# A change to a kernel

A Trainium2 kernel in raw Bass. Each change is traced through the code before it is run; then its result is given, and at the end why.

## The inputs

The reference program's inputs, by name, type and shape:

~~~text
x: float32 [8, 56, 256]
ctx_512: float32 [8, 1500, 64]
L0_xattn_Wq: float32 [2048, 256]
L0_xattn_w_kc_q: float32 [16, 128, 192]
L0_xattn_w_kc_kv: float32 [16, 128, 64]
L0_xattn_W_qr: float32 [16, 192, 64]
L0_xattn_W_kr: float32 [16, 64, 64]
L0_xattn_Wo: float32 [256, 2048]
L0_ffn_W1: float32 [7, 256, 256]
L0_ffn_Wg: float32 [7, 256, 256]
L0_ffn_W2: float32 [7, 256, 256]
L0_ffn_Ws1: float32 [256, 256]
L0_ffn_Wsg: float32 [256, 256]
L0_ffn_Ws2: float32 [256, 256]
L0_ffn_gate_w: float32 [256, 7]
L0_ffn_gate_b: float32 [7]
L0_ffn_biases: float32 [7]
~~~

## The kernel

This version passes the check below. Parts that the changes do not touch are left out, as marked.

~~~python
from contextlib import ExitStack
import numpy as np
import concourse.bass as bass
from concourse import mybir
F32 = mybir.dt.float32
F16 = mybir.dt.float16
ALU = mybir.AluOpType
ACT = mybir.ActivationFunctionType
X_AXIS = mybir.AxisListType.X
BATCH, SEQ, DM = 8, 56, 256
KEYS, DC = 1500, 64
HEADS, DK, DCQ, RANK = 16, 128, 192, 64
PAIRS = HEADS // 2
TOK = BATCH * SEQ
HALF = PAIRS * SEQ
ROWS = 2 * HALF
KP, KT_N = 125, 12
STEPS = 2 * KT_N
RT = ROWS // 128
MXQ = 3
MXC = KEYS // MXQ
CHUNKS = RT * MXQ
RING = 12
TT, TP = 4, 112
EXPERTS, ROUTED, TOP_K, HID = 8, 7, 3, 256
LN_EPS = 1e-5
TAIL_AFTER = 3
QS = 16.0
WS, HS = 64.0, 16.0
EW = 3 * 2 * HID
W_PARTS = 3
FIRST_ORDER = [0, 4, 1, 5, 2, 6, 3]
POOL_TILES = [0, 1, 2, 4, 6, 8, 10]
DVE_TILES = [t for t in range(KT_N) if t not in POOL_TILES]
POOL_ADDS, DVE_ADDS = 2 * (len(POOL_TILES) - 1), 2 * (len(DVE_TILES) - 1)
def max_chunks_at(k):
    return [c for c in range(CHUNKS) if 3 + c * 17 // CHUNKS == k]
def high_at(c):
    return (7, 9, 12) if c < 7 else (6, 8, 10)
def low_at(c):
    return (9, 21, 23) if c < 7 else (9, 12, 14)
def adds_after(tiles, t, j):
    i = max(tiles.index(t), 1)
    return 2 * (i - 1) + j + 1
def build(nc, x, ctx, wqr, wkr, kcq, wq, kckv, wo, w_exp, gate_w, gate_b, biases, before, cos, sin, out):
    es = ExitStack()
    with es:
        def sb(name, shape, dt=F32):
            return es.enter_context(nc.sbuf_tensor(name, shape, dt))
        def sem(name):
            return es.enter_context(nc.semaphore(name))
# ... lines 52 to 55 left out
        V = [sb(f"V{i}", [KP, KT_N, DC]) for i in range(2)]
        roped = sb("roped", [KP, KT_N, DC])
        rot = sb("rot", [KP, KT_N, DC])
        K_split = sb("K_split", [KP, KT_N, 2 * DC], F16)
        kv = sb("kv", [128, BATCH, KT_N * DC])
        cs = sb("cs", [KP, 2, KT_N * DC])
        W = sb("W", [128, 12288])
        Wq = W[:, 0:4096].rearrange("p (h d) -> p h d", h=HEADS)
        Kcq = W[0:96, 4096:8192].rearrange("p (h c k) -> p h c k", h=HEADS, c=2)
# ... lines 65 to 69 left out
        G = sb("G", [128, 11776])
        Wqr = G[:, 0:1536].rearrange("p (n q) -> p n q", n=PAIRS)
        Wkr = G[:, 1536:2560].rearrange("p (n c) -> p n c", n=PAIRS)
        Kckv = G[:, 2560:3584].rearrange("p (h c) -> p h c", h=HEADS)
# ... lines 74 to 77 left out
        A3 = G[:, 9728:11776].rearrange("p (n c k) -> p n c k", n=PAIRS, c=2)
# ... lines 79 to 93 left out
        VF = sb("VF", [128, PAIRS, DM])
# ... lines 95 to 103 left out
        ident = sb("ident", [128, 128])
# ... lines 105 to 118 left out
        gate = {name: kvf[0:TP, 4100 + 16 * i:4114 + 16 * i].rearrange("p (i e) -> p i e", i=2)
                for i, name in enumerate(("logit", "shifted", "exp", "prob", "biased", "rank", "picked"))}
        gate1 = {name: kvf[0:TP, 4300 + 4 * i:4302 + 4 * i] for i, name in enumerate(("max", "sum", "rsum", "wsum", "rwsum"))}
        weight = kvf[0:TP, 4400:4428].rearrange("p (i e) -> p i e", i=TT)
        above, equal = (kvf[0:TP, 4500 + 100 * i:4598 + 100 * i].rearrange("p (i e f) -> p i e f", i=2, e=ROUTED) for i in range(2))
        banks = [es.enter_context(nc.psum_tensor(f"bank{i}", [128, 512], F32)) for i in range(8)]
        MX, ST, PV, AUX = banks[0:2], banks[2:5], banks[5], banks[6:8]
        in_x, in_fold1, in_fold2, in_wq, in_vfold, in_kv0, in_kvs, in_cs, in_gate, in_experts = (
            sem("in_" + n) for n in ("x", "fold1", "fold2", "wq", "vfold", "kv0", "kvs", "cs", "gate", "experts"))
        consts_ready, clear_ready = sem("consts_ready"), sem("clear_ready")
        pool_seq, dve_seq = sem("pool_seq"), sem("dve_seq")
        var_ready, std_ready, xn_ready, xt_made, xt_act, xt_dve = (
            sem(n) for n in ("var_ready", "std_ready", "xn_ready", "xt_made", "xt_act", "xt_dve"))
        fold_made, fold_act, fold_dve, q_made, q0_hi_ready, q0_lo_ready, q_copied, q_staged, q_lo_staged, q_spread, vf_made, vf_ready = (
            sem(n) for n in ("fold_made", "fold_act", "fold_dve", "q_made", "q0_hi_ready", "q0_lo_ready", "q_copied", "q_staged",
                             "q_lo_staged", "q_spread", "vf_made", "vf_ready"))
        rope_ready, k_hi_ready, k_lo_ready, kt_made, kt_ready, k_hi1_copied, v_copied = (
            sem(n) for n in ("rope_ready", "k_hi_ready", "k_lo_ready", "kt_made", "kt_ready", "k_hi1_copied", "v_copied"))
        mx_made, mx_read, mx_whole, mx16_ready, m_made, m_ready = (
            sem(n) for n in ("mx_made", "mx_read", "mx_whole", "mx16_ready", "m_made", "m_ready"))
        st_made, exp_done, pv_done, ctx_saved, dve_added, pool_added = (
            sem(n) for n in ("st_made", "exp_done", "pv_done", "ctx_saved", "dve_added", "pool_added"))
# ... lines 141 to 147 left out
        def batches(eng, body):
            body(0, 0)
            with eng.Fori(0, 2) as n:
                body(n, 1)
                body(n, 2)
            for b in (5, 6, 7):
                body(0, b)
        def first(n, c):
            return c == 0
        def has_next(n, c):
            return c < 7
        def has_rope(n, c):
            return c < 6
        @block.sync
        def _(sp):
            sp.dma_start(Wqr, wqr).then_inc(in_fold1, 16)
            sp.wait_ge(clear_ready, 1)
            for j in range(2):
                sp.dma_start(Wkr[64 * j:64 * j + 64, :, 64 * j:64 * j + 64], wkr[64 * j:64 * j + 64]).then_inc(in_fold1, 16)
            sp.dma_start(x_sb[:], x.rearrange("(i p) d -> p i d", p=TP)).then_inc(in_x, 16)
            sp.dma_start(Kcq, kcq).then_inc(in_fold2, 16)
            sp.dma_start(kv[0:KP, 0, :], ctx[0].rearrange("(p t) c -> p (t c)", p=KP)).then_inc(in_kv0, 16)
            sp.dma_start(cs[:, 0, :], cos).then_inc(in_cs, 16)
            sp.dma_start(cs[:, 1, :], sin).then_inc(in_cs, 16)
            sp.dma_start(Wq, wq.rearrange("(h k) d -> k h d", k=DK)).then_inc(in_wq, 16)
            sp.dma_start(Kckv, kckv).then_inc(in_vfold, 16)
            sp.dma_start(WoT, wo).then_inc(in_vfold, 16)
            for b in range(1, BATCH):
                sp.dma_start(kv[0:KP, b, :], ctx[b].rearrange("(p t) c -> p (t c)", p=KP)).then_inc(in_kvs, 16)
            sp.dma_start(gw[:], gate_w).then_inc(in_gate, 16)
            sp.dma_start(gb[:], gate_b).then_inc(in_gate, 16)
            sp.dma_start(bi[:], biases).then_inc(in_gate, 16)
            sp.dma_start(bef[:], before).then_inc(in_gate, 16)
            def copy_v(n, c):
                b = 2 * n + c
                sp.wait_ge(rope_ready, b + 1)
                if c >= 2:
                    sp.wait_ge(pv_done, KT_N * (b - 1))
                sp.dma_start(V[c % 2][:], roped[:]).then_inc(v_copied, 16)
            def copy_k(n, c):
                b = 2 * n + c
                sp.wait_ge(kt_ready, 2 * (b + 1))
                sp.dma_start(K_hi1[c % 2][0:64], K_both[c % 2][0:64]).then_inc(k_hi1_copied, 16)
            def load_expert(n, c):
                b = 2 * n + c
                if c >= 1:
                    sp.wait_ge(w_lo_ready, W_PARTS * b)
                sp.dma_start(raw_w, w_exp[bass.ds(b, 1)].rearrange("e p n -> (e p) n")).then_inc(in_experts, 16)
            copy_v(0, 0)
            copy_k(0, 0)
            Qh, Ql = (q[:, ROWS:].rearrange("p (b j n) -> p b j n", b=BATCH - 1, j=2) for q in (Q_hi, Q_lo))
            Sh, Sl = (q[:, HALF:].rearrange("p (b n) -> p b n", b=BATCH - 1) for q in (stage_hi, stage_lo))
            sp.wait_ge(q_staged, PAIRS)
            for j in range(2):
                for to in range(2):
                    sp.dma_start(Qh[64 * to:64 * to + 64, :, j], Sh[64 * j:64 * j + 64]).then_inc(q_spread, 16)
            sp.wait_ge(q_lo_staged, PAIRS)
            for j in range(2):
                sp.dma_start(Ql[0:64, :, j], Sl[64 * j:64 * j + 64]).then_inc(q_spread, 16)
            sp.wait_ge(q_spread, 6 * 16)
            sp.wait_ge(vf_ready, PAIRS)
            def normaliser(n, c):
                b = 2 * n + c
                sp.wait_ge(sum_saved, b + 1)
                for j in range(2):
                    sp.dma_start(sums_thin[64 * j:64 * j + 64, :], sums[64 * j:64 * j + 1, :]).then_inc(sum_thin, 16)
                sp.wait_ge(recip_done, b + 1)
                for j in range(2):
                    sp.dma_start(recip_row[j:j + 1, :], recip_thin[64 * j:64 * j + 64, :]).then_inc(recip_rowed, 16)
                sp.wait_ge(recip_rowed, 32 * (b + 1))
                for j in range(2):
                    sp.dma_start(recip[64 * j:64 * j + 64, :],
                                 recip_row[j:j + 1, :].unsqueeze(1).to_broadcast([1, 64, HALF])).then_inc(recip_wide, 16)
            def body(n, c):
                if has_next(n, c):
                    copy_v(n, c + 1)
                load_expert(n, c)
                if has_next(n, c):
                    copy_k(n, c + 1)
                if not first(n, c):
                    normaliser(n, c - 1)
# ... lines 229 to 235 left out
        def _(pool):
            nc.gpsimd.memset(Wkr, 0.0).then_inc(clear_ready, 1)
            nc.gpsimd.memset(ident[:], 0.0)
            nc.gpsimd.memset(ident16[:], 0.0)
            nc.gpsimd.memset(ones[:], 1.0).then_inc(pool_seq, 1)
            pool.wait_ge(pool_seq, 1)
            for m in (ident, ident16):
                last = nc.gpsimd.affine_select(out=m[:], in_=m[:], compare_op=ALU.not_equal, fill=1.0, base=0,
                                               pattern=[[-1, 128]], channel_multiplier=1)
            last.then_inc(consts_ready, 1)
            pool.wait_ge(consts_ready, 1)
            for i in range(2):
                nc.gpsimd.memset(K_hi1[i][64:128], 0.0)
            nc.gpsimd.memset(Q_lo[64:128, :].bitcast(F32), 0.0).then_inc(clear_ready, 1)
            pool.wait_ge(clear_ready, 2)
            for i in range(2):
                last = nc.gpsimd.memset(K_hi1[i][64:65], -QS)
            last.then_inc(consts_ready, 1)
            pool.wait_ge(consts_ready, 2)
            def rope(n, c):
                b = 2 * n + c
                raw = kvf[0:KP, bass.ds(b * (KT_N * DC), KT_N * DC)].rearrange("p (t c) -> p t c", c=DC)
                cosv, sinv = (cs[:, i, :].rearrange("p (t c) -> p t c", c=DC) for i in range(2))
                if c >= 1:
                    pool.wait_ge(v_copied, 16 * b)
                    pool.wait_ge(k_lo_ready, b)
                nc.gpsimd.tensor_tensor(roped[:], raw, cosv, ALU.mult)
                h = DC // 2
                nc.gpsimd.tensor_tensor(rot[:, :, 0:h], raw[:, :, h:DC], sinv[:, :, 0:h], ALU.mult)
                nc.gpsimd.tensor_tensor(rot[:, :, h:DC], raw[:, :, 0:h], sinv[:, :, h:DC], ALU.mult).then_inc(pool_seq, 1)
                pool.wait_ge(pool_seq, 2 + b)
                nc.gpsimd.tensor_tensor(roped[:], roped[:], rot[:], ALU.add).then_inc(rope_ready, 1)
            def low(n, c):
                b = 2 * n + c
                pool.wait_ge(k_hi_ready, b + 1)
                nc.gpsimd.tensor_tensor(K_split[:, :, DC:2 * DC], roped[:], K_split[:, :, 0:DC], ALU.subtract)\
                    .then_inc(k_lo_ready, 1)
            def add(n, c, i, j):
                b = 2 * n + c
                t = POOL_TILES[i]
                pool.wait_ge(exp_done, STEPS * b + 2 * t + j + 1)
                to = acc_pool[c % 2][:, j, :]
                if i == 1:
                    a = Pr[:, (2 * POOL_TILES[0] + j) % RING, :]
                else:
                    a = to
                    pool.wait_ge(pool_added, POOL_ADDS * b + 2 * (i - 1) + j - 1)
                nc.gpsimd.tensor_tensor(to, a, Pr[:, (2 * t + j) % RING, :], ALU.add).then_inc(pool_added, 1)
            pool.wait_ge(in_cs, 32)
            pool.wait_ge(in_kv0, 16)
            rope(0, 0)
            low(0, 0)
            pool.wait_ge(in_kvs, 16 * (BATCH - 1))
            rope(0, 1)
            for p in range(PAIRS):
                pool.wait_ge(q_staged, p + 1)
                part = slice(SEQ * p, SEQ * p + SEQ)
                hi, lo, q = (v.rearrange("q (b n) -> q b n", b=BATCH)[:, 1:, part] for v in (stage_hi, stage_lo, stage_q))
                nc.gpsimd.tensor_tensor(lo, q, hi, ALU.subtract).then_inc(q_lo_staged, 1)
            low(0, 1)
            def body(n, c):
                for j in range(2):
                    add(n, c, 1, j)
                if has_rope(n, c):
                    rope(n, c + 2)
                for i in range(2, len(POOL_TILES)):
                    if i == len(POOL_TILES) - 1 and has_rope(n, c):
                        low(n, c + 2)
                    for j in range(2):
                        add(n, c, i, j)
            batches(pool, body)
        @block.scalar
        def _(act):
            def copy(to, of, **k):
                return nc.scalar.activation(to, of, ACT.Copy, **k)
            def k_hi(n, c):
                b = 2 * n + c
                act.wait_ge(rope_ready, b + 1)
                if c >= 1:
                    act.wait_ge(kt_made, 2 * b)
                copy(K_split[:, :, 0:DC], roped[:]).then_inc(k_hi_ready, 1)
            def kt(n, c, i):
                b = 2 * n + c
                act.wait_ge(kt_made, 2 * b + i + 1)
                of = AUX[i][:, :].bitcast(F16).rearrange("p (t k) -> p t k", k=128)[:, 0:6, 0:KP]
                copy(K_both[c % 2][:, 6 * i:6 * i + 6, :], of).then_inc(kt_ready, 1)
            def m_row(n, c, j):
                b = 2 * n + c
                act.wait_ge(m_made, 2 * b + j + 1)
                copy(Q_lo[64:65, bass.ds(b * ROWS + j * HALF, HALF)], AUX[j][64:65, 0:HALF]).then_inc(m_ready, 1)
            def w_high(n, c, i):
                b = 2 * n + c
                act.wait_ge(in_experts, 16 * (b + 1))
                part = EW // W_PARTS
                copy(W_hi_flat[:, bass.ds(b * EW + i * part, part)], raw_w[:, i * part:(i + 1) * part], scale=WS)\
                    .then_inc(w_hi_ready, 1)
            def save_ctx(n, c):
                b = 2 * n + c
                act.wait_ge(pv_done, KT_N * (b + 1))
                if c >= 1:
                    act.wait_ge(ctx_ready, b)
                copy(ctx_raw[:], PV[:, 0:HALF]).then_inc(ctx_saved, 1)
            def save_sums(n, c):
                b = 2 * n + c
                act.wait_ge(sum_made, b + 1)
                if c >= 1:
                    act.wait_ge(sum_thin, 32 * b)
                copy(sums[:], AUX[0][:, 0:HALF]).then_inc(sum_saved, 1)
            def norm(g):
                act.wait_ge(var_ready, g + 2)
                nc.scalar.activation(std[:, 2 * g:2 * g + 2], rstd[:, 2 * g:2 * g + 2], ACT.Sqrt).then_inc(std_ready, 1)
            def spread_x(g):
                act.wait_ge(xt_made, TT + g + 1)
                for to in (x_hi, xnT):
                    for i in range(2):
                        last = copy(to[:, :, TP * (2 * g + i):TP * (2 * g + i + 1)],
                                    banks[6][:, 2 * TP * i:2 * TP * (i + 1)].rearrange("p (c n) -> p c n", c=2))
                last.then_inc(xt_act, 1)
            def gate_exp(g):
                act.wait_ge(logits_shifted, g + 1)
                nc.scalar.activation(gate["exp"], gate["shifted"], ACT.Exp).then_inc(gexp_done, 1)
            fold_to = [lambda p: (A1[:, p], banks[p][0:96, 0:256]), lambda p: (A2T[:, p], banks[p][:, 0:128]),
                       lambda p: (A2[:, p], banks[p][:, 0:128]), lambda p: (A3T[:, p], banks[p][:, 0:256]),
                       lambda p: (A3[:, p], banks[p][:, 0:256])]
            for s in range(5):
                for p in range(0, PAIRS, 2):
                    act.wait_ge(fold_made, PAIRS * s + p + 1)
                    to, of = fold_to[s](p)
                    if len(to.shape) == 3:
                        of = of.rearrange("p (c n) -> p c n", c=2)
                    copy(to, of).then_inc(fold_act, 1)
                if s == 0:
                    act.wait_ge(var_ready, 1)
                    nc.scalar.activation(std[:], rstd[:], ACT.Sqrt).then_inc(std_ready, 1)
                    nc.scalar.preload_act_table(ACT.Exp)
                if s == 3:
                    k_hi(0, 0)
                if s == 4:
                    for i in range(2):
                        kt(0, 0, i)
                if s == 2:
                    for i in (0, 2):
                        act.wait_ge(xt_made, i + 1)
                        copy(xnT[:, :, TP * i:TP * i + TP], banks[i][:, 0:2 * TP].rearrange("p (c n) -> p c n", c=2))\
                            .then_inc(xt_act, 1)
            for p in range(PAIRS):
                act.wait_ge(q_made, p + 1)
                of = banks[2 + p % 6]
                for j in range(2):
                    for to in range(2):
                        last = copy(Q_hi[64 * to:64 * to + 64, HALF * j + SEQ * p:HALF * j + SEQ * p + SEQ],
                                    of[64 * j:64 * j + 64, 0:SEQ], scale=QS)
                last.then_inc(q0_hi_ready, 1)
                q, hi = (v.rearrange("q (b n) -> q b n", b=BATCH)[:, :, SEQ * p:SEQ * p + SEQ] for v in (stage_q, stage_hi))
                of = of[:, 0:TOK].rearrange("q (b s) -> q b s", b=BATCH)
                copy(q, of, scale=QS).then_inc(q_copied, 1)
                copy(hi[:, 1:], of[:, 1:], scale=QS).then_inc(q_staged, 1)
            k_hi(0, 1)
            for p in range(PAIRS):
                act.wait_ge(vf_made, p + 1)
                copy(VF[:, p], banks[2 + p % 4][:, 0:DM]).then_inc(vf_ready, 1)
            for j in range(2):
                m_row(0, 0, j)
            def body(n, c):
                b = 2 * n + c
                for k in range(STEPS):
                    act.wait_ge(st_made, STEPS * b + k + 1)
                    if not (first(n, c) and k < RING):
                        bb, kk = (b, k - RING) if k >= RING else (b - 1, k - RING + STEPS)
                        act.wait_ge(pv_done, KT_N * bb + kk // 2 + 1)
                        t, j = kk // 2, kk % 2
                        if t in POOL_TILES:
                            act.wait_ge(pool_added, POOL_ADDS * bb + adds_after(POOL_TILES, t, j))
                        else:
                            act.wait_ge(dve_added, DVE_ADDS * bb + adds_after(DVE_TILES, t, j))
                    nc.scalar.activation(Pr[:, k % RING, :], ST[k % 3][0:KP, 0:HALF], ACT.Exp, scale=1.0 / QS)\
                        .then_inc(exp_done, 1)
                    if k < 2 and has_next(n, c):
                        kt(n, c + 1, k)
                    if k == 2 and not first(n, c):
                        save_ctx(n, c - 1)
                    if k == 7 and not first(n, c):
                        save_sums(n, c - 1)
                    if k in high_at(c):
                        w_high(n, c, high_at(c).index(k))
                    if k == 13 and has_rope(n, c):
                        k_hi(n, c + 2)
                    if k in (21, 22) and has_next(n, c):
                        m_row(n, c + 1, k - 21)
                    if c == 7:
                        if k == 9:
                            norm(0)
                        if k == 14:
                            spread_x(0)
                        if k == 18:
                            gate_exp(0)
# ... lines 432 to 450 left out
        def _(dve):
            chain = [0]
            def link(ins):
                chain[0] += 1
                ins.then_inc(dve_seq, 1)
                dve.wait_ge(dve_seq, chain[0])
            def norm(tiles):
                lo, hi = tiles[0], tiles[-1] + 1
                for i in tiles:
                    last = nc.vector.bn_stats(stats[:, i, :], x_sb[:, i, :])
                link(last)
                for i in tiles:
                    last = nc.vector.bn_aggr(mv[:, i, :], stats[:, i, :])
                link(last)
                nc.vector.tensor_scalar(rstd[:, lo:hi], mv[:, lo:hi, 1], LN_EPS, None, ALU.add).then_inc(var_ready, 1)
            def normalise(tiles, k, xn):
                lo, hi = tiles[0], tiles[-1] + 1
                dve.wait_ge(std_ready, k + 1)
                link(nc.vector.reciprocal(rstd[:, lo:hi], std[:, lo:hi]))
                for i in tiles:
                    last = nc.vector.tensor_scalar(xn[:, i, :], x_sb[:, i, :], mv[:, i, 0:1], rstd[:, i:i + 1],
                                                   ALU.subtract, ALU.mult)
                last.then_inc(xn_ready, 1)
            fold_to = [lambda p: (A1[:, p], banks[p][0:96, 0:256]), lambda p: (A2T[:, p], banks[p][:, 0:128]),
                       lambda p: (A2[:, p], banks[p][:, 0:128]), lambda p: (A3T[:, p], banks[p][:, 0:256]),
                       lambda p: (A3[:, p], banks[p][:, 0:256])]
            for s in range(5):
                for p in range(1, PAIRS, 2):
                    dve.wait_ge(fold_made, PAIRS * s + p + 1)
                    to, of = fold_to[s](p)
                    if len(to.shape) == 3:
                        of = of.rearrange("p (c n) -> p c n", c=2)
                    nc.vector.tensor_copy(to, of).then_inc(fold_dve, 1)
                if s == 0:
                    dve.wait_ge(in_x, 16)
                    norm(range(TT))
                if s == 1:
                    normalise(range(TT), 0, xn1)
                if s == 2:
                    for i in (1, 3):
                        dve.wait_ge(xt_made, i + 1)
                        nc.vector.tensor_copy(xnT[:, :, TP * i:TP * i + TP],
                                              banks[i][:, 0:2 * TP].rearrange("p (c n) -> p c n", c=2)).then_inc(xt_dve, 1)
            def reduce_chunk(n, c, i, of=None):
                b = 2 * n + c
                dve.wait_ge(mx_made, CHUNKS * b + i + 1)
                r, q = divmod(i if of is None else of, MXQ)
                nc.vector.tensor_reduce(mx_part[:, r, q:q + 1], MX[(c + i) % 2][:, 0:MXC],
                                        X_AXIS, ALU.max).then_inc(mx_read, 1)
            def maxima(n, c):
                b = 2 * n + c
                dve.wait_ge(mx_read, CHUNKS * (b + 1))
                nc.vector.tensor_reduce(mx[:], mx_part[:], X_AXIS, ALU.max).then_inc(mx_whole, 1)
                dve.wait_ge(mx_whole, b + 1)
                nc.vector.tensor_scalar(mx16[:], mx[:], 1.0 / QS, None, ALU.mult).then_inc(mx16_ready, 1)
            def add(n, c, t, j):
                b = 2 * n + c
                i = DVE_TILES.index(t)
                if i == 0:
                    return
                dve.wait_ge(exp_done, STEPS * b + 2 * t + j + 1)
                to = acc_dve[c % 2][:, j, :]
                if i == 1:
                    a = Pr[:, (2 * DVE_TILES[0] + j) % RING, :]
                else:
                    a = to
                    dve.wait_ge(dve_added, DVE_ADDS * b + 2 * (i - 1) + j - 1)
                nc.vector.tensor_tensor(to, a, Pr[:, (2 * t + j) % RING, :], ALU.add).then_inc(dve_added, 1)
            def merge(n, c):
                b = 2 * n + c
                dve.wait_ge(pool_added, POOL_ADDS * (b + 1))
                dve.wait_ge(dve_added, DVE_ADDS * (b + 1))
                nc.vector.tensor_tensor(acc_dve[c % 2], acc_dve[c % 2], acc_pool[c % 2], ALU.add).then_inc(sum_merged, 1)
            def w_low(n, c, i):
                b = 2 * n + c
                dve.wait_ge(w_hi_ready, W_PARTS * b + i + 1)
                part = EW // W_PARTS
                at = bass.ds(b * EW + i * part, part)
                nc.vector.scalar_tensor_tensor(W_lo_flat[:, at], raw_w[:, i * part:(i + 1) * part], WS, W_hi_flat[:, at],
                                               ALU.mult, ALU.subtract).then_inc(w_lo_ready, 1)
            def reciprocals(n, c):
                b = 2 * n + c
                dve.wait_ge(sum_thin, 32 * (b + 1))
                nc.vector.reciprocal(recip_thin[:], sums_thin[:]).then_inc(recip_done, 1)
            def context(n, c):
                b = 2 * n + c
                dve.wait_ge(recip_wide, 32 * (b + 1))
                dve.wait_ge(ctx_saved, b + 1)
                at = SEQ * (c % 2)
                nc.vector.tensor_tensor(ctxT[:, :, at:at + SEQ], ctx_raw[:].rearrange("p (h s) -> p h s", h=PAIRS),
                                        recip[:].rearrange("p (h s) -> p h s", h=PAIRS), ALU.mult).then_inc(ctx_ready, 1)
            def residual(tile):
                dve.wait_ge(proj_made, tile + 1)
                at = x_flat[:, bass.ds(tile * DM, DM)]
                nc.vector.tensor_tensor(at, AUX[1][0:TP, 0:DM], at, ALU.add).then_inc(x1_ready, 1)
            def first_rows(i):
                for q in range(MXQ):
                    reduce_chunk(0, 0, MXQ * i + q, MXQ * FIRST_ORDER[i] + q)
# ... lines 549 to 587 left out
            def x_low(g):
                dve.wait_ge(xt_act, 2 + g + 1)
                for i in range(2):
                    part = slice(TP * (2 * g + i), TP * (2 * g + i + 1))
                    last = nc.vector.tensor_tensor(x_lo[:, :, part],
                                                   banks[6][:, 2 * TP * i:2 * TP * (i + 1)].rearrange("p (c n) -> p c n", c=2),
                                                   x_hi[:, :, part], ALU.subtract)
                last.then_inc(x_lo_ready, 1)
# ... lines 596 to 608 left out
            def body(n, c):
                for k in range(STEPS + 2):
                    if has_next(n, c):
                        for i in max_chunks_at(k):
                            reduce_chunk(n, c + 1, i)
                    if k >= 2 and (k - 2) // 2 in DVE_TILES:
                        add(n, c, (k - 2) // 2, k % 2)
                    if k == 10 and not first(n, c):
                        reciprocals(n, c - 1)
                    if k in low_at(c):
                        w_low(n, c, low_at(c).index(k))
                    if k == 15 and not first(n, c):
                        context(n, c - 1)
                    if k == 18 and c % 2 == 0 and not first(n, c):
                        residual(n + c // 2 - 1)
                    if k == 19 and has_next(n, c):
                        maxima(n, c + 1)
                    if c == 7:
                        if k == 6:
                            dve.wait_ge(x1_ready, 2)
                            norm((0, 1))
                        if k == 11:
                            normalise((0, 1), 1, xn2)
                        if k == 16:
                            x_low(0)
                        if k == 20:
                            gating(0)
                merge(n, c)
            batches(dve, body)
            for u in range(2 * EXPERTS):
# ... lines 639 to 645 left out
                nc.vector.tensor_tensor(h_lo[u % 2].rearrange("p c n -> p (c n)"), h_sb,
                                        h_hi[u % 2].rearrange("p c n -> p (c n)"), ALU.subtract).then_inc(h_lo_ready, 1)
                if u >= 1:
                    combine(u - 1)
# ... lines 650 to 660 left out
                    x_low(1)
                    gating(1)
            combine(2 * EXPERTS - 1)
        @block.tensor
        def _(pe):
            def folded(s, p):
                pe.wait_ge(fold_act if p % 2 == 0 else fold_dve, 4 * s + p // 2 + 1)
            pe.wait_ge(consts_ready, 1)
            pe.wait_ge(in_fold1, 48)
            for p in range(PAIRS):
                for c in range(2):
                    last = nc.tensor.matmul(banks[p][0:96, 128 * c:128 * c + 128], Wqr[:, p, 96 * c:96 * c + 96],
                                            Wkr[:, p, :], start=True, stop=True)
                last.then_inc(fold_made, 1)
            pe.wait_ge(in_fold2, 16)
            for p in range(PAIRS):
                folded(0, p)
                for c in range(2):
                    for j in range(2):
                        last = nc.tensor.matmul(banks[p][64 * j:64 * j + 64, 0:128], A1[:, p, c, 64 * j:64 * j + 64],
                                                Kcq[:, p + PAIRS * j, c, :], start=(c == 0), stop=(c == 1))
                last.then_inc(fold_made, 1)
            for p in range(PAIRS):
                folded(1, p)
                nc.tensor.transpose(banks[p][:, 0:128], A2T[:, p, :], ident[:]).then_inc(fold_made, 1)
            pe.wait_ge(xn_ready, 1)
            for i in range(TT):
# ... lines 688 to 706 left out
            def kt(n, c):
                b = 2 * n + c
                pe.wait_ge(k_lo_ready, b + 1)
                for t in range(KT_N):
                    to = AUX[t // 6][:, :].bitcast(F16)[:, 128 * (t % 6):128 * (t % 6) + KP]
                    last = nc.tensor.transpose(to, K_split[:, t, :], ident16[0:KP, 0:KP])
                    if t % 6 == 5:
                        last.then_inc(kt_made, 1)
            def max_chunk(n, c, i, of=None):
                b = 2 * n + c
                if i == 0:
                    pe.wait_ge(kt_ready, 2 * (b + 1))
                if not (c == 0 and i < 2):
                    pe.wait_ge(mx_read, CHUNKS * b + i - 1)
                r, q = divmod(i if of is None else of, MXQ)
                nc.tensor.matmul(MX[(c + i) % 2][:, 0:MXC], Q_hi[:, bass.ds(b * ROWS + 128 * r, 128)],
                                 K_both[c % 2][:, 4 * q:4 * q + 4, :].rearrange("p t k -> p (t k)"),
                                 start=True, stop=True).then_inc(mx_made, 1)
            def m_row(n, c):
                b = 2 * n + c
                pe.wait_ge(mx16_ready, b + 1)
                for j in range(2):
                    for r in range(RT):
                        lo, hi = max(128 * r, HALF * j), min(128 * r + 128, HALF * j + HALF)
                        if lo < hi:
                            last = nc.tensor.matmul(AUX[j][64:65, lo - HALF * j:hi - HALF * j], mx16[:, r:r + 1],
                                                    ident16[:, lo - 128 * r:hi - 128 * r], start=True, stop=True)
                    last.then_inc(m_made, 1)
            def pv(n, c, t):
                b = 2 * n + c
                pe.wait_ge(exp_done, STEPS * b + 2 * t + 2)
                if t == 0:
                    pe.wait_ge(v_copied, 16 * (b + 1))
                    if c >= 1:
                        pe.wait_ge(ctx_saved, b)
                for j in range(2):
                    last = nc.tensor.matmul(PV[64 * j:64 * j + 64, 0:HALF], V[c % 2][:, t, :], Pr[:, (2 * t + j) % RING, :],
                                            start=(t == 0), stop=(t == KT_N - 1))
                last.then_inc(pv_done, 1)
            def row_sums(n, c):
                b = 2 * n + c
                pe.wait_ge(sum_merged, b + 1)
                for j in range(2):
                    last = nc.tensor.matmul(AUX[0][64 * j:64 * j + 64, 0:HALF], ones[0:KP, :], acc_dve[c % 2][:, j, :],
                                            start=True, stop=True)
                last.then_inc(sum_made, 1)
            def project(n, c, parts):
                b = 2 * n + c
                if parts[0] == 0:
                    pe.wait_ge(ctx_ready, b + 1)
                for p in parts:
                    last = nc.tensor.matmul(AUX[1][0:TP, 0:DM], ctxT[:, p, :], VF[:, p, :], start=(p == 0), stop=(p == PAIRS - 1))
                if parts[-1] == PAIRS - 1:
                    last.then_inc(proj_made, 1)
            folded(4, 6)
            folded(4, 7)
            kt(0, 0)
            def first_rows(i, q):
                r = FIRST_ORDER[i]
                if q == 0:
                    heads = range(128 * r // SEQ, (128 * r + 127) // SEQ + 1)
                    pe.wait_ge(q0_hi_ready, max(h % PAIRS for h in heads) + 1)
                max_chunk(0, 0, MXQ * i + q, MXQ * r + q)
            for p in range(PAIRS):
                folded(4, p)
                if p in (4, 5):
                    pe.wait_ge(kt_ready, p - 3)
                if p >= 6:
                    pe.wait_ge(q_staged, p - 5)
                for c in range(2):
                    last = nc.tensor.matmul(banks[2 + p % 6][:, 0:TOK], A3[:, p, c, :], xnT[:, c, :],
                                            start=(c == 0), stop=(c == 1))
                    if p >= 3 and c == 0:
                        first_rows(p - 3, 0)
                last.then_inc(q_made, 1)
                if p >= 3:
                    first_rows(p - 3, 1)
                    first_rows(p - 3, 2)
            pe.wait_ge(in_vfold, 32)
            for p in range(PAIRS):
                if p < 4:
                    pe.wait_ge(q_staged, p + 1 + 6 * (p < 2))
                else:
                    pe.wait_ge(vf_ready, p - 3)
                for j in range(2):
                    last = nc.tensor.matmul(banks[2 + p % 4][64 * j:64 * j + 64, 0:DM], Kckv[:, p + PAIRS * j, :],
                                            WoT[:, p + PAIRS * j, :], start=True, stop=True)
                last.then_inc(vf_made, 1)
                if p >= 2:
                    first_rows(5 + (p - 2) // 3, (p - 2) % 3)
            pe.wait_ge(q_staged, 6)
            m_row(0, 0)
            pe.wait_ge(consts_ready, 2)
            pe.wait_ge(q0_lo_ready, PAIRS)
            pe.wait_ge(vf_ready, PAIRS)
            def transpose_x(g):
                pe.wait_ge(xn_ready, g + 2)
                for i in range(2):
                    for c in range(2):
                        last = nc.tensor.transpose(banks[6][:, TP * (2 * i + c):TP * (2 * i + c) + TP],
                                                   xn2[:, 2 * g + i, 128 * c:128 * c + 128], ident[0:TP, 0:TP])
                last.then_inc(xt_made, 1)
            def gate_logits(g):
                if g == 0:
                    pe.wait_ge(in_gate, 64)
                pe.wait_ge(xt_act, 2 + g + 1)
                pe.wait_ge(x1_ready, 3 + g)
                for i in range(2):
                    for c in range(2):
                        last = nc.tensor.matmul(banks[7][0:TP, 16 * i:16 * i + ROUTED],
                                                xnT[:, c, TP * (2 * g + i):TP * (2 * g + i + 1)], gw[:, c, :],
                                                start=(c == 0), stop=(c == 1))
                last.then_inc(gate_made, 1)
# ... lines 820 to 844 left out
            def body(n, c):
                b = 2 * n + c
                for k in range(STEPS):
                    t, j = divmod(k, 2)
                    rows = bass.ds(b * ROWS + HALF * j, HALF)
                    if k == 0:
                        pe.wait_ge(m_ready, 2 * (b + 1))
                        pe.wait_ge(k_hi1_copied, 16 * (b + 1))
                    if not (first(n, c) and k < 3):
                        pe.wait_ge(exp_done, STEPS * b + k - 2)
                    nc.tensor.matmul(ST[k % 3][0:KP, 0:HALF], K_both[c % 2][:, t, :], Q_hi[:, rows], start=True, stop=False)
                    nc.tensor.matmul(ST[k % 3][0:KP, 0:HALF], K_hi1[c % 2][:, t, :], Q_lo[:, rows], start=False, stop=True)\
                        .then_inc(st_made, 1)
                    if first(n, c) and k == 0:
                        pe.wait_ge(q_spread, 6 * 16)
                    if has_next(n, c):
                        if k == 0:
                            kt(n, c + 1)
                        for i in max_chunks_at(k)[:1]:
                            max_chunk(n, c + 1, i)
                    if k == 1 and not first(n, c):
                        pv(n, c - 1, KT_N - 1)
                    if j == 1 and t >= 1:
                        pv(n, c, t - 1)
                    if has_next(n, c):
                        for i in max_chunks_at(k)[1:]:
                            max_chunk(n, c + 1, i)
                    if k == 6 and not first(n, c):
                        if has_next(n, c):
                            pe.wait_ge(kt_ready, 2 * (b + 2))
                        row_sums(n, c - 1)
                    if k in (16, 17) and c % 2 == 0 and not first(n, c):
                        project(n, c - 1, range(4 * (k - 16), 4 * (k - 15)))
                    if c == 7 and k == 12:
                        pe.wait_ge(sum_saved, 7)
                        transpose_x(0)
                    if c == 7 and k == 17:
                        gate_logits(0)
                    if k == 21 and has_next(n, c):
                        if not first(n, c):
                            pe.wait_ge(sum_saved, b)
                        m_row(n, c + 1)
# ... lines 887 to 905 left out
def rotary_tables():
    inv_freq = np.float32(1.0) / np.float32(10000.0) ** (np.arange(0, DC, 2, dtype=np.float32) / np.float32(DC))
    angle = np.arange(KEYS, dtype=np.float32)[:, None] * inv_freq[None, :]
    sin, cos = (np.repeat(f(angle), 2, axis=-1).astype(np.float32) for f in (np.sin, np.cos))
    sin[:, :DC // 2] *= -1
    return [np.ascontiguousarray(a.reshape(KP, KT_N * DC)) for a in (cos, sin)]
def kernel(**inputs):
# ... lines 913 to 916 left out
    def by_pair(w):
        return lay(w.reshape(2, PAIRS, w.shape[1], w.shape[2]).transpose(0, 2, 1, 3).reshape(2 * w.shape[1], PAIRS, -1))
# ... lines 919 to 940 left out
    args = [nc.dram_tensor(f"in_{n}", v.shape, mybir.dt.from_np(v.dtype), kind="ExternalInput").ap() for n, v in arrays.items()]
    out = nc.dram_tensor("out", (TOK, DM), F32, kind="ExternalOutput").ap()
# ... lines 943 to 946 left out
~~~

## The check

Each version is built for the chip and then run in the instruction-level simulator with its race detector on. The run must end, and the outputs must be finite and agree with the reference within bounds. A version can fail by a data race, a semaphore race, a deadlock, NaN or inf, wrong values, a read of memory that it has not written, or a refusal by the build. The simulator fills memory that was never written with NaN and refuses most reads of bytes that still belong to an earlier tile.

## Change 1, to the kernel above

~~~diff
--- before.py
+++ after.py
@@ -19,11 +19,13 @@
 RT = ROWS // 128
 MXQ = 3
 MXC = KEYS // MXQ
+WARM_UP = 9
 CHUNKS = RT * MXQ
 RING = 12
 TT, TP = 4, 112
 EXPERTS, ROUTED, TOP_K, HID = 8, 7, 3, 256
 LN_EPS = 1e-5
+KT_AFTER = 2
 TAIL_AFTER = 3
 QS = 16.0
 WS, HS = 64.0, 16.0
@@ -123,15 +125,16 @@
         above, equal = (kvf[0:TP, 4500 + 100 * i:4598 + 100 * i].rearrange("p (i e f) -> p i e f", i=2, e=ROUTED) for i in range(2))
         banks = [es.enter_context(nc.psum_tensor(f"bank{i}", [128, 512], F32)) for i in range(8)]
         MX, ST, PV, AUX = banks[0:2], banks[2:5], banks[5], banks[6:8]
-        in_x, in_fold1, in_fold2, in_wq, in_vfold, in_kv0, in_kvs, in_cs, in_gate, in_experts = (
-            sem("in_" + n) for n in ("x", "fold1", "fold2", "wq", "vfold", "kv0", "kvs", "cs", "gate", "experts"))
+        VF_BANKS = [banks[i] for i in (4, 5, 2, 3)]
+        in_x, in_fold1, in_fold2, in_wq, in_vfold, in_kv0, in_kv1, in_kvs, in_cs, in_gate, in_experts = (
+            sem("in_" + n) for n in ("x", "fold1", "fold2", "wq", "vfold", "kv0", "kv1", "kvs", "cs", "gate", "experts"))
         consts_ready, clear_ready = sem("consts_ready"), sem("clear_ready")
         pool_seq, dve_seq = sem("pool_seq"), sem("dve_seq")
         var_ready, std_ready, xn_ready, xt_made, xt_act, xt_dve = (
             sem(n) for n in ("var_ready", "std_ready", "xn_ready", "xt_made", "xt_act", "xt_dve"))
-        fold_made, fold_act, fold_dve, q_made, q0_hi_ready, q0_lo_ready, q_copied, q_staged, q_lo_staged, q_spread, vf_made, vf_ready = (
+        fold_made, fold_act, fold_dve, q_made, q0_hi_ready, q0_lo_ready, q_copied, q_staged, q_lo_staged, q1_spread, q_spread, vf_made, vf_ready = (
             sem(n) for n in ("fold_made", "fold_act", "fold_dve", "q_made", "q0_hi_ready", "q0_lo_ready", "q_copied", "q_staged",
-                             "q_lo_staged", "q_spread", "vf_made", "vf_ready"))
+                             "q_lo_staged", "q1_spread", "q_spread", "vf_made", "vf_ready"))
         rope_ready, k_hi_ready, k_lo_ready, kt_made, kt_ready, k_hi1_copied, v_copied = (
             sem(n) for n in ("rope_ready", "k_hi_ready", "k_lo_ready", "kt_made", "kt_ready", "k_hi1_copied", "v_copied"))
         mx_made, mx_read, mx_whole, mx16_ready, m_made, m_ready = (
@@ -164,15 +167,16 @@
             sp.wait_ge(clear_ready, 1)
             for j in range(2):
                 sp.dma_start(Wkr[64 * j:64 * j + 64, :, 64 * j:64 * j + 64], wkr[64 * j:64 * j + 64]).then_inc(in_fold1, 16)
+            sp.dma_start(Kcq, kcq).then_inc(in_fold2, 16)
             sp.dma_start(x_sb[:], x.rearrange("(i p) d -> p i d", p=TP)).then_inc(in_x, 16)
-            sp.dma_start(Kcq, kcq).then_inc(in_fold2, 16)
+            sp.dma_start(Wq, wq.rearrange("(h k) d -> k h d", k=DK)).then_inc(in_wq, 16)
             sp.dma_start(kv[0:KP, 0, :], ctx[0].rearrange("(p t) c -> p (t c)", p=KP)).then_inc(in_kv0, 16)
             sp.dma_start(cs[:, 0, :], cos).then_inc(in_cs, 16)
             sp.dma_start(cs[:, 1, :], sin).then_inc(in_cs, 16)
-            sp.dma_start(Wq, wq.rearrange("(h k) d -> k h d", k=DK)).then_inc(in_wq, 16)
+            sp.dma_start(kv[0:KP, 1, :], ctx[1].rearrange("(p t) c -> p (t c)", p=KP)).then_inc(in_kv1, 16)
             sp.dma_start(Kckv, kckv).then_inc(in_vfold, 16)
             sp.dma_start(WoT, wo).then_inc(in_vfold, 16)
-            for b in range(1, BATCH):
+            for b in range(2, BATCH):
                 sp.dma_start(kv[0:KP, b, :], ctx[b].rearrange("(p t) c -> p (t c)", p=KP)).then_inc(in_kvs, 16)
             sp.dma_start(gw[:], gate_w).then_inc(in_gate, 16)
             sp.dma_start(gb[:], gate_b).then_inc(in_gate, 16)
@@ -198,12 +202,14 @@
             Qh, Ql = (q[:, ROWS:].rearrange("p (b j n) -> p b j n", b=BATCH - 1, j=2) for q in (Q_hi, Q_lo))
             Sh, Sl = (q[:, HALF:].rearrange("p (b n) -> p b n", b=BATCH - 1) for q in (stage_hi, stage_lo))
             sp.wait_ge(q_staged, PAIRS)
-            for j in range(2):
-                for to in range(2):
-                    sp.dma_start(Qh[64 * to:64 * to + 64, :, j], Sh[64 * j:64 * j + 64]).then_inc(q_spread, 16)
+            for of, spread in ((slice(0, 1), q1_spread), (slice(1, BATCH - 1), q_spread)):
+                for j in range(2):
+                    for to in range(2):
+                        sp.dma_start(Qh[64 * to:64 * to + 64, of, j], Sh[64 * j:64 * j + 64, of]).then_inc(spread, 16)
             sp.wait_ge(q_lo_staged, PAIRS)
             for j in range(2):
                 sp.dma_start(Ql[0:64, :, j], Sl[64 * j:64 * j + 64]).then_inc(q_spread, 16)
+            sp.wait_ge(q1_spread, 4 * 16)
             sp.wait_ge(q_spread, 6 * 16)
             sp.wait_ge(vf_ready, PAIRS)
             def normaliser(n, c):
@@ -256,14 +262,13 @@
                 b = 2 * n + c
                 raw = kvf[0:KP, bass.ds(b * (KT_N * DC), KT_N * DC)].rearrange("p (t c) -> p t c", c=DC)
                 cosv, sinv = (cs[:, i, :].rearrange("p (t c) -> p t c", c=DC) for i in range(2))
-                if c >= 1:
-                    pool.wait_ge(v_copied, 16 * b)
-                    pool.wait_ge(k_lo_ready, b)
+                pool.wait_ge(v_copied, 16 * b)
+                pool.wait_ge(k_lo_ready, b)
                 nc.gpsimd.tensor_tensor(roped[:], raw, cosv, ALU.mult)
                 h = DC // 2
                 nc.gpsimd.tensor_tensor(rot[:, :, 0:h], raw[:, :, h:DC], sinv[:, :, 0:h], ALU.mult)
                 nc.gpsimd.tensor_tensor(rot[:, :, h:DC], raw[:, :, 0:h], sinv[:, :, h:DC], ALU.mult).then_inc(pool_seq, 1)
-                pool.wait_ge(pool_seq, 2 + b)
+                pool.wait_ge(pool_seq, 1 + b)
                 nc.gpsimd.tensor_tensor(roped[:], roped[:], rot[:], ALU.add).then_inc(rope_ready, 1)
             def low(n, c):
                 b = 2 * n + c
@@ -282,10 +287,7 @@
                     pool.wait_ge(pool_added, POOL_ADDS * b + 2 * (i - 1) + j - 1)
                 nc.gpsimd.tensor_tensor(to, a, Pr[:, (2 * t + j) % RING, :], ALU.add).then_inc(pool_added, 1)
             pool.wait_ge(in_cs, 32)
-            pool.wait_ge(in_kv0, 16)
-            rope(0, 0)
-            low(0, 0)
-            pool.wait_ge(in_kvs, 16 * (BATCH - 1))
+            pool.wait_ge(in_kv1, 16)
             rope(0, 1)
             for p in range(PAIRS):
                 pool.wait_ge(q_staged, p + 1)
@@ -293,6 +295,7 @@
                 hi, lo, q = (v.rearrange("q (b n) -> q b n", b=BATCH)[:, 1:, part] for v in (stage_hi, stage_lo, stage_q))
                 nc.gpsimd.tensor_tensor(lo, q, hi, ALU.subtract).then_inc(q_lo_staged, 1)
             low(0, 1)
+            pool.wait_ge(in_kvs, 16 * (BATCH - 2))
             def body(n, c):
                 for j in range(2):
                     add(n, c, 1, j)
@@ -358,7 +361,7 @@
                        lambda p: (A2[:, p], banks[p][:, 0:128]), lambda p: (A3T[:, p], banks[p][:, 0:256]),
                        lambda p: (A3[:, p], banks[p][:, 0:256])]
             for s in range(5):
-                for p in range(0, PAIRS, 2):
+                for p in range(0, PAIRS, 2 if s < 4 else 1):
                     act.wait_ge(fold_made, PAIRS * s + p + 1)
                     to, of = fold_to[s](p)
                     if len(to.shape) == 3:
@@ -368,11 +371,8 @@
                     act.wait_ge(var_ready, 1)
                     nc.scalar.activation(std[:], rstd[:], ACT.Sqrt).then_inc(std_ready, 1)
                     nc.scalar.preload_act_table(ACT.Exp)
-                if s == 3:
+                if s == 4:
                     k_hi(0, 0)
-                if s == 4:
-                    for i in range(2):
-                        kt(0, 0, i)
                 if s == 2:
                     for i in (0, 2):
                         act.wait_ge(xt_made, i + 1)
@@ -390,10 +390,13 @@
                 of = of[:, 0:TOK].rearrange("q (b s) -> q b s", b=BATCH)
                 copy(q, of, scale=QS).then_inc(q_copied, 1)
                 copy(hi[:, 1:], of[:, 1:], scale=QS).then_inc(q_staged, 1)
+                if p == KT_AFTER:
+                    for i in range(2):
+                        kt(0, 0, i)
             k_hi(0, 1)
             for p in range(PAIRS):
                 act.wait_ge(vf_made, p + 1)
-                copy(VF[:, p], banks[2 + p % 4][:, 0:DM]).then_inc(vf_ready, 1)
+                copy(VF[:, p], VF_BANKS[p % 4][:, 0:DM]).then_inc(vf_ready, 1)
             for j in range(2):
                 m_row(0, 0, j)
             def body(n, c):
@@ -473,8 +476,8 @@
                 last.then_inc(xn_ready, 1)
             fold_to = [lambda p: (A1[:, p], banks[p][0:96, 0:256]), lambda p: (A2T[:, p], banks[p][:, 0:128]),
                        lambda p: (A2[:, p], banks[p][:, 0:128]), lambda p: (A3T[:, p], banks[p][:, 0:256]),
-                       lambda p: (A3[:, p], banks[p][:, 0:256])]
-            for s in range(5):
+                       ]
+            for s in range(4):
                 for p in range(1, PAIRS, 2):
                     dve.wait_ge(fold_made, PAIRS * s + p + 1)
                     to, of = fold_to[s](p)
@@ -491,6 +494,16 @@
                         dve.wait_ge(xt_made, i + 1)
                         nc.vector.tensor_copy(xnT[:, :, TP * i:TP * i + TP],
                                               banks[i][:, 0:2 * TP].rearrange("p (c n) -> p c n", c=2)).then_inc(xt_dve, 1)
+            dve.wait_ge(in_cs, 32)
+            dve.wait_ge(in_kv0, 16)
+            raw, cosv, sinv = (v.rearrange("p (t c) -> p t c", c=DC) for v in (kv[0:KP, 0, :], cs[:, 0, :], cs[:, 1, :]))
+            h = DC // 2
+            nc.vector.tensor_tensor(roped[:], raw, cosv, ALU.mult)
+            nc.vector.tensor_tensor(rot[:, :, 0:h], raw[:, :, h:DC], sinv[:, :, 0:h], ALU.mult)
+            link(nc.vector.tensor_tensor(rot[:, :, h:DC], raw[:, :, 0:h], sinv[:, :, h:DC], ALU.mult))
+            nc.vector.tensor_tensor(roped[:], roped[:], rot[:], ALU.add).then_inc(rope_ready, 1)
+            dve.wait_ge(k_hi_ready, 1)
+            nc.vector.tensor_tensor(K_split[:, :, DC:2 * DC], roped[:], K_split[:, :, 0:DC], ALU.subtract).then_inc(k_lo_ready, 1)
             def reduce_chunk(n, c, i, of=None):
                 b = 2 * n + c
                 dve.wait_ge(mx_made, CHUNKS * b + i + 1)
@@ -664,8 +677,13 @@
         @block.tensor
         def _(pe):
             def folded(s, p):
-                pe.wait_ge(fold_act if p % 2 == 0 else fold_dve, 4 * s + p // 2 + 1)
+                if s == 4:
+                    pe.wait_ge(fold_act, 4 * s + p + 1)
+                else:
+                    pe.wait_ge(fold_act if p % 2 == 0 else fold_dve, 4 * s + p // 2 + 1)
             pe.wait_ge(consts_ready, 1)
+            for i in range(WARM_UP):
+                nc.tensor.matmul(banks[7][:, 0:128], ident[:], ident[:], start=True, stop=True)
             pe.wait_ge(in_fold1, 48)
             for p in range(PAIRS):
                 for c in range(2):
@@ -758,9 +776,6 @@
                     last = nc.tensor.matmul(AUX[1][0:TP, 0:DM], ctxT[:, p, :], VF[:, p, :], start=(p == 0), stop=(p == PAIRS - 1))
                 if parts[-1] == PAIRS - 1:
                     last.then_inc(proj_made, 1)
-            folded(4, 6)
-            folded(4, 7)
-            kt(0, 0)
             def first_rows(i, q):
                 r = FIRST_ORDER[i]
                 if q == 0:
@@ -769,6 +784,10 @@
                 max_chunk(0, 0, MXQ * i + q, MXQ * r + q)
             for p in range(PAIRS):
                 folded(4, p)
+                if p == KT_AFTER + 1:
+                    folded(4, 6)
+                    folded(4, 7)
+                    kt(0, 0)
                 if p in (4, 5):
                     pe.wait_ge(kt_ready, p - 3)
                 if p >= 6:
@@ -785,15 +804,15 @@
             pe.wait_ge(in_vfold, 32)
             for p in range(PAIRS):
                 if p < 4:
-                    pe.wait_ge(q_staged, p + 1 + 6 * (p < 2))
+                    pe.wait_ge(q_staged, (3, 4, 7, 8)[p])
                 else:
                     pe.wait_ge(vf_ready, p - 3)
                 for j in range(2):
-                    last = nc.tensor.matmul(banks[2 + p % 4][64 * j:64 * j + 64, 0:DM], Kckv[:, p + PAIRS * j, :],
+                    last = nc.tensor.matmul(VF_BANKS[p % 4][64 * j:64 * j + 64, 0:DM], Kckv[:, p + PAIRS * j, :],
                                             WoT[:, p + PAIRS * j, :], start=True, stop=True)
                 last.then_inc(vf_made, 1)
-                if p >= 2:
-                    first_rows(5 + (p - 2) // 3, (p - 2) % 3)
+                if p < 6:
+                    first_rows(5 + p // 3, p % 3)
             pe.wait_ge(q_staged, 6)
             m_row(0, 0)
             pe.wait_ge(consts_ready, 2)
@@ -855,7 +874,9 @@
                     nc.tensor.matmul(ST[k % 3][0:KP, 0:HALF], K_both[c % 2][:, t, :], Q_hi[:, rows], start=True, stop=False)
                     nc.tensor.matmul(ST[k % 3][0:KP, 0:HALF], K_hi1[c % 2][:, t, :], Q_lo[:, rows], start=False, stop=True)\
                         .then_inc(st_made, 1)
-                    if first(n, c) and k == 0:
+                    if first(n, c) and k == 3:
+                        pe.wait_ge(q1_spread, 4 * 16)
+                    if first(n, c) and k == STEPS - 1:
                         pe.wait_ge(q_spread, 6 * 16)
                     if has_next(n, c):
                         if k == 0:
~~~

### Trace

1. Hunks in order.
- Constants: `WARM_UP`, `KT_AFTER = 2`.
- Semaphores: `VF_BANKS` = banks 4, 5, 2, 3; new `in_kv1` and `q1_spread`.
- sync: loads reordered; ctx[1] counted on `in_kv1`, the rest on `in_kvs`.
- sync: the Q_hi spread is split into batch 1 (`q1_spread`) and batches 2 to 7 (`q_spread`).
- pool `rope`: waits made unconditional; `pool_seq` threshold 1 + b.
- pool: rope(0,0)/low(0,0) removed; the `in_kvs` wait moves later.
- act: stage 4 of the fold takes all eight p; `k_hi(0, 0)` moves to s == 4; `kt(0, 0, i)` goes after q copy 2; VF is read from `VF_BANKS`.
- dve: stage 4 dropped; batch 0 rope and K low half added.
- pe `folded`: new thresholds for s == 4; nine warm-up matmuls into bank 7.
- pe: `folded(4, 6)`, `folded(4, 7)`, `kt(0, 0)` move from before the q loop to p == 3.
- pe: VF waits, banks and `first_rows` positions change.
- pe body: `q1_spread` wait at k == 3, `q_spread` wait at k == 23.

2. Loads. Kcq, Wq and ctx[0] keep their semaphores, so issue position alone changes. `in_kv1` reaches 16 once. `in_kvs` receives 6 increments of 16 = 96, and the pool waits `16 * (BATCH - 2)` = 96 before `body`, whose first rope reads batch 2. Every raw row is waited for.

3. Pool rope counts. `ones` memset gives `pool_seq` 1. rope(0,1) brings it to 2 and waits `1 + b` = 2. Batch 7 brings it to 8 and waits 8. For b = 1, `v_copied` 16 and `k_lo_ready` 1 protect `roped` from the batch 0 readers: the copy to V, and act's k_hi, which precedes DVE's low half through `dve.wait_ge(k_hi_ready, 1)`. Counts agree.

4. DVE rope of batch 0. Inputs kv, cs, roped and rot start at partition 0, so no two-quadrant case arises. `link(...)` on the third product makes the DVE wait for its own semaphore before the add; the Trainium skill's Vector page says that a same-engine read-after-write needs such a wait. The linked instruction is the last of three in a strict FIFO, so the products before it are covered. `rope_ready` 1 comes from DVE, and pool's second increment follows `k_lo_ready` 1, so the two producers do not mix.

5. Does batch 0 rope deadlock? DVE finishes stages 0 to 3, then needs `in_cs`, `in_kv0` and `k_hi_ready` 1. Act reaches `k_hi(0, 0)` after its eight stage 4 copies, which need only `fold_made`. PE needs `fold_act` and then `k_lo_ready` 1 at p == 3. Act's `kt(0,0,i)` stands after q copy 2, and q 0 to 2 are issued by PE before kt. No cycle.

6. fold counts. Stages 0 to 3 give `fold_act` 4 each = 16; stage 4 gives 8 more = 24. `folded(4, p)` waits 17 + p, which is exactly the copy of A3[:, p]. For reading A3[:, p], that is right.

7. Which other order did the moved waits carry? Formerly `folded(4, 6)` and `folded(4, 7)` stood before the q loop: `fold_act` 20 and `fold_dve` 20, all eight A3 copies done, so every bank was empty. Now at p = 0 the only wait printed is `folded(4, p)`: `fold_act` >= 17. PE then writes `banks[2 + p % 6][:, 0:TOK]`, that is bank 2, columns 0 to 447, all partitions.

8. Who uses bank 2 then? Stage 4's list entry is `(A3[:, p], banks[p][:, 0:256])`, so act's copy for p = 2 reads bank 2, columns 0 to 255, and posts `fold_act` 19. At 17 only p = 0 is copied; p = 1 and p = 2 are still to come on act's queue. Question: does another wait order q 0 after 19? `xt_made` and `xn_ready` belong to earlier steps, and `fold_made` runs from PE to act, the wrong direction. Within the printed code, nothing orders the PE write after the act read.

9. The same for the next trips. q 1 writes bank 3 after `fold_act` >= 18, while the copy of bank 3 posts 20. q 2 writes bank 4 after 19, while its copy posts 21. At p = 3 `folded(4, 7)` waits 24, so q 3 and later are safe. Three trips are open, each by two copies.

10. Could the left-out lines of PE (the x transposes and fold stages 3 and 4) close it? They would have to end with a wait for the stage 4 copies. The printed later waits `folded(4, p)`, 17 and up, would then be idle; those lines cannot be seen, and no printed line requires such a wait. Act's order is one copy at a time and PE is released at the first, so the overlap arises on the ordinary schedule. The PSUM page of the Trainium skill also says that a TensorE write and a ScalarE read of one bank and quadrant at the same time raise a collision and are not arbitrated.

11. kt and AUX. kt(0,0) at p == 3 writes banks 6 and 7 after 24. q 4 and q 5 reuse them after `kt_ready` 1 and 2. MX banks 0 and 1 are first written by `first_rows` at p = 3, after 24. These hold.

12. VF banks. p = 0 uses bank 4, last held by q 2: `q_staged` 3. p = 1, bank 5, q 3: 4. p = 2, bank 2, q 6: 7. p = 3, bank 3, q 7: 8. p >= 4 waits `vf_ready` p - 3, the previous copy from that bank. Act reads the same `VF_BANKS[p % 4]`. `first_rows(5 + p // 3, p % 3)` for p < 6 covers rows 5 and 6 once each; the q0_hi wait of 8 depends on act copies that do not need VF.

13. Spread. `q1_spread` gets 4 × 16 = 64; `q_spread` gets 4 + 2 = 6 × 16 = 96. The first max chunk of batch 1 is at k = 3 and follows the new wait. Q_lo of batch 1 and Q_hi of batch 2 are read after k = 23, following 96. The warm-up reads `ident` after `consts_ready` 1, and its bank 7 is next overwritten by PE itself.

14. Weighing. Everything but the start of the q loop closes. There the moved waits were the only printed guard for banks 2, 3 and 4, and PE is released two act copies too early. The forecast is that the race detector reports the q 0 matmul into bank 2 against act's A3 copy from bank 2. Wrong A3 values would be the consequence, but the race is met first. The remaining doubt is a wait in the left-out PE lines.

Verdict before the run: it fails with a data race (chance of passing: 6 in 100).

### Result

The version failed with a data race.

~~~text
PsumBankConflict: PSUM bank conflict (core 0): PE WRITE(bank2) and the earlier Activation READ(bank2) both use PSUM bank 2, partitions 0-31, and nothing orders them: the earlier instruction is Activation instruction #22 and engine PE is only synchronized with Activation instructions through #20.
Prior Instruction I-707 : ACT Activation wait:S[fold_made]>=35 out=[dt.float32@G_set+10240:[[11776, 128], [1, 256]]] in=[dt.float32@bank2_set:[[512, 128], [1, 256]], 0, 1, 0] func=ActivationFunctionType.Copy  update:S[fold_act]++1
Current Instruction I-3183 :  PE Matmult wait:S[fold_act]>=17 out=[dt.float32@bank2_set:[[512, 128], [1, 448]]] in=[dt.float32@xnT_set:[[896, 128], [1, 448]], dt.float32@G_set+9728:[[11776, 128], [1, 128]]] start_tensor_calc=True stop_tensor_calc=False tile_size=(128, 128) tile_position=(0, 0) 
~~~

## Trying a fix

Steps 7 to 9 found this fault. I-707 is the A3 copy for p = 2 (`fold_made` >= 35); it posts `fold_act` 19. I-3183 is q 0, released at 17. The repair must wait for copy p + 2, which empties the bank of q p.

~~~diff
--- before.py
+++ after.py
@@ -784,5 +784,5 @@
                 max_chunk(0, 0, MXQ * i + q, MXQ * r + q)
             for p in range(PAIRS):
-                folded(4, p)
+                folded(4, min(p + 2, PAIRS - 1))
                 if p == KT_AFTER + 1:
                     folded(4, 6)
~~~

q 0, 1 and 2 now wait for `fold_act` 19, 20 and 21, the copies out of banks 2, 3 and 4; these counts also cover A3[:, p]. Later trips wait for at most 24, the final count. The copies need only `fold_made` from matmuls already issued, so no cycle arises. The remaining risk is the later `q_spread` wait: buffers laid out in left-out lines might be reused before the spread has read them. Chance of passing: 85 in 100.

The patched version passed the check.

The pass confirms that no reported hazard is left once q 0, q 1 and q 2 wait for the copies out of banks 2, 3 and 4; the patched version was not run on a chip. The patch cures the fault and keeps the later `kt(0, 0)`. It gives up the overlap of those three matmul groups with the next two A3 copies. No printed line shows another place to mend.

## Why change 1 failed

The rule that decides the case is in the message and on the PSUM page of the Trainium skill: a TensorE write and a ScalarE read of one bank and quadrant need an order. Before the change, `folded(4, 6)` and `folded(4, 7)` ahead of the q loop gave it for every bank.

A chip would be harmed (not run): such a pair can end with status 1004 and corrupt the read, and an early write would put q data into A3.

The trace in hindsight. The forecast was right, and step 8 decided it with exactly the pair in the message. Step 9's figures recount correctly, and the patched version waits for those copies too.

One step has false words. Step 12 says `first_rows(5 + p // 3, p % 3)` "covers rows 5 and 6 once each"; 5 and 6 are indices into `FIRST_ORDER`, so the row tiles are 6 and 3. Its wait of 8 is still right for both.

Step 10 left open a wait in the left-out PE lines; the message settles it, since PE was synchronized with Activation only through #20. The trace named no second fault, and the patched version's pass showed none.

To carry over. When a wait is moved into a loop, list every buffer the old place protected: here it guarded the PSUM banks the loop overwrites as well as the A3 operand it reads, and the bank index was two ahead of the loop index.
